# Reordering of the setup stage and the first two graph units: projection banks and timing, transposes, y scaling, stage splits and column sums across the PE, ACT, DVE and Pool programs

A Trainium2 kernel in raw Bass, reviewed for correctness before it was run.

## The reference

~~~python
import numpy as np
import jax
import jax.numpy as jnp
def _softmax(x, axis=-1):
    return jax.nn.softmax(x, axis=axis)
def _gelu(x):
    return jax.nn.gelu(x, approximate=True)
def _silu(x):
    return jax.nn.silu(x)
def _sigmoid(x):
    return jax.nn.sigmoid(x)
def _layernorm(x, axis=-1, eps=1e-05):
    m = jnp.mean(x, axis=axis, keepdims=True)
    v = jnp.var(x, axis=axis, keepdims=True)
    return (x - m) / jnp.sqrt(v + eps)
def _scatter_add(tgt, idx, src, axis=0):
    return tgt.at[idx].add(src)
def _segment_sum(src, seg, n):
    return jax.ops.segment_sum(src, seg, n)
kernel_name = 'mk_adj_ffn_d1_adj_r2_8a59fe'
def setup_inputs(seed: int=0):
    np.random.seed(seed)
    _w = jnp.asarray
    def _rec_inputs():
        import jax
        import jax.numpy as jnp
        _gk = jax.random.key(seed)
        x = 7.22e-05 + 1 * jax.random.normal(jax.random.fold_in(_gk, 1), (8, 2048, 128), jnp.float32)
        _w = (1.0 + jnp.arange(2048, dtype=jnp.float32)) ** (-0.5)
        _w = _w / _w.mean()
        _pij = jnp.clip(0.00390625 * _w[:, None] * _w[None, :], 0.0, 1.0)
        _a = jax.random.uniform(jax.random.fold_in(_gk, 2), (2048, 2048)) < _pij
        _a = jnp.logical_or(_a, jnp.swapaxes(_a, -1, -2))
        _a = jnp.logical_or(_a, jnp.eye(2048, dtype=bool))
        _af = _a.astype(jnp.float32)
        _af = _af * jax.random.uniform(jax.random.fold_in(_gk, 3), (2048, 2048), jnp.float32, 0.05, 0.119748)
        adj = _af
        return (x, adj)
    x, adj = _rec_inputs()
    def _L0_gnn_setup():
        import jax, jax.numpy as jnp
        import numpy as np
        B, N, F_IN, F_OUT = (8, 2048, 128, 128)
        key = jax.random.key(seed)
        k1, k2, k3 = jax.random.split(key, 3)
        H = jax.random.normal(k1, (B, N, F_IN), dtype=jnp.float32)
        W = jax.random.normal(k2, (F_IN, F_OUT), dtype=jnp.float32) * (1.0 / np.sqrt(F_IN))
        A = jax.random.normal(k3, (N, N), dtype=jnp.float32) * (1.414 * np.sqrt(2.0 / (N + N)))
        return {'H': H, 'W': W, 'A': A}
    _L0_gnn_all = _L0_gnn_setup()
    _L0_gnn_in = {k: v for k, v in _L0_gnn_all.items() if k in ('W',)}
    del _L0_gnn_all
    def _L0_ffn_setup():
        import jax, jax.numpy as jnp
        import numpy as np
        NUM_EXPERTS = 8
        TOP_K = 2
        B, S, D = (8, 4096, 128)
        def _moe(tokens, router_w, w1, b1, w2, b2):
            N = tokens.shape[0]
            E = router_w.shape[0]
            logits = tokens.astype(jnp.float32) @ router_w.astype(jnp.float32).T
            probs = jax.nn.softmax(logits, axis=-1)
            rw, re = jax.lax.top_k(probs, TOP_K)
            if TOP_K > 1:
                rw = rw / jnp.maximum(rw.sum(-1, keepdims=True), 1e-12)
            rw = rw.astype(tokens.dtype)
            combine = jnp.zeros((N, E), tokens.dtype).at[jnp.arange(N)[:, None], re].set(rw)
            out = tokens
            for e in range(E):
                h = jax.nn.gelu(tokens @ w1[e] + b1[e], approximate=False)
                y = h @ w2[e] + b2[e]
                out = out + combine[:, e:e + 1] * y
            return out
        key = jax.random.key(seed)
        ks = jax.random.split(key, 4)
        scale = 1.0 / np.sqrt(D).astype(np.float32)
        return {'input_embeddings': jax.random.normal(ks[0], (B, S, D), jnp.float32), 'router_w': jax.random.normal(ks[1], (NUM_EXPERTS, D), jnp.float32) * scale, 'w1': jax.random.normal(ks[2], (NUM_EXPERTS, D, D), jnp.float32) * scale, 'b1': jnp.zeros((NUM_EXPERTS, D), jnp.float32), 'w2': jax.random.normal(ks[3], (NUM_EXPERTS, D, D), jnp.float32) * scale, 'b2': jnp.zeros((NUM_EXPERTS, D), jnp.float32)}
    _L0_ffn_all = _L0_ffn_setup()
    _L0_ffn_in = {k: v for k, v in _L0_ffn_all.items() if k in ('router_w', 'w1', 'b1', 'w2', 'b2')}
    del _L0_ffn_all
    return {'x': x, 'adj': adj, 'L0_gnn_W': _L0_gnn_in['W'], 'L0_ffn_router_w': _L0_ffn_in['router_w'], 'L0_ffn_w1': _L0_ffn_in['w1'], 'L0_ffn_b1': _L0_ffn_in['b1'], 'L0_ffn_w2': _L0_ffn_in['w2'], 'L0_ffn_b2': _L0_ffn_in['b2']}
def reference(x, adj, L0_gnn_W, L0_ffn_router_w, L0_ffn_w1, L0_ffn_b1, L0_ffn_w2, L0_ffn_b2):
    import jax
    import jax.numpy as jnp
    def _L0_gnn_ref(H, W, A):
        import jax, jax.numpy as jnp
        import numpy as np
        B, N, F_IN, F_OUT = (8, 2048, 128, 128)
        HW = jnp.einsum('bnf,fo->bno', H, W)
        A_norm = jax.nn.relu((A + A.T) * 0.5)
        D = jnp.sum(A_norm, axis=1)
        D_safe = jnp.where(D > 0, D, 1.0)
        d_inv_sqrt = jnp.where(D > 0, D_safe ** (-0.5), 0.0)
        DAD = d_inv_sqrt[:, None] * A_norm * d_inv_sqrt[None, :]
        L_norm = jnp.eye(N, dtype=H.dtype) - DAD
        out = jnp.einsum('nm,bmo->bno', L_norm, HW)
        return jax.nn.relu(out)
    def _L0_ffn_ref(input_embeddings, router_w, w1, b1, w2, b2):
        import jax, jax.numpy as jnp
        import numpy as np
        NUM_EXPERTS = 8
        TOP_K = 2
        B, S, D = (8, 4096, 128)
        def _moe(tokens, router_w, w1, b1, w2, b2):
            N = tokens.shape[0]
            E = router_w.shape[0]
            logits = tokens.astype(jnp.float32) @ router_w.astype(jnp.float32).T
            probs = jax.nn.softmax(logits, axis=-1)
            rw, re = jax.lax.top_k(probs, TOP_K)
            if TOP_K > 1:
                rw = rw / jnp.maximum(rw.sum(-1, keepdims=True), 1e-12)
            rw = rw.astype(tokens.dtype)
            combine = jnp.zeros((N, E), tokens.dtype).at[jnp.arange(N)[:, None], re].set(rw)
            out = tokens
            for e in range(E):
                h = jax.nn.gelu(tokens @ w1[e] + b1[e], approximate=False)
                y = h @ w2[e] + b2[e]
                out = out + combine[:, e:e + 1] * y
            return out
        b, s, d = input_embeddings.shape
        tokens = input_embeddings.reshape(b * s, d)
        return _moe(tokens, router_w, w1, b1, w2, b2).reshape(b, s, d)
    x = x + _L0_gnn_ref(_layernorm(x, axis=-1), L0_gnn_W, adj)
    x = x + _L0_ffn_ref(_layernorm(x, axis=-1), L0_ffn_router_w, L0_ffn_w1, L0_ffn_b1, L0_ffn_w2, L0_ffn_b2)
    return x
_drawn_inputs = setup_inputs
def setup_inputs(seed=0):
    import zlib
    import numpy as np
    out = dict(_drawn_inputs(seed))
    spreads = {'L0_ffn_b1': (0.0, 0.354), 'L0_ffn_b2': (0.0, 0.1)}
    factors = {}
    for name, (base, spread) in spreads.items():
        noise = np.random.default_rng([zlib.crc32(name.encode()), seed]).standard_normal(out[name].shape)
        drawn = base * np.exp(spread * noise) if base else spread * noise
        out[name] = jnp.asarray(drawn.astype(out[name].dtype))
    for name, factor in factors.items():
        out[name] = (out[name] * factor).astype(out[name].dtype)
    return out
~~~

## The kernel before

This version passed the check below.

Parts that the change does not touch are left out, as marked.

~~~python
import concourse.bass as bass
from concourse import mybir
from contextlib import ExitStack
FP32 = mybir.dt.float32
FP32R = mybir.dt.float32r
ALU = mybir.AluOpType
ACT = mybir.ActivationFunctionType
AX = mybir.AxisListType
P = 128
class Plan:
    pass
def wait(eng, semaphore, n):
    if not isinstance(n, int) or n > 0:
        eng.wait_ge(semaphore, n)
def block(m, k):
    return 16 * k + m if k < 8 else 16 * m + k - 120
def gnn_moe_kernel(nc, x, adj, gnn_w, router_w, w1, b1, w2, b2, out):
    B, N, D = x.shape
    E = router_w.shape[0]
    MB = N // P
    CW = 512
    Q = CW // P
    U = 2 * MB
# ... lines 24 to 28 left out
    v.s_dram = nc.dram_tensor("s_scratch", (MB, P, 2, MB, P), FP32, kind="Internal").ap()
    v.z_dram = nc.dram_tensor("z_scratch", (U, P, 2, CW), FP32, kind="Internal").ap()
    v.c_dram = nc.dram_tensor("c_scratch", (U, 3 * E, CW), FP32, kind="Internal").ap()
    v.res_dram = nc.dram_tensor("res_scratch", (U, P, CW), FP32, kind="Internal").ap()
# ... lines 33 to 35 left out
    with ctx:
# ... lines 37 to 47 left out
        def sem(name):
            return ctx.enter_context(nc.semaphore(name))
        v.banks = [ctx.enter_context(nc.psum_tensor(f"bank{i}", [P, 512], FP32)) for i in range(8)]
# ... lines 51 to 78 left out
        ends = [0, 0, 0]
        for i, start in enumerate((y0_at, misc, stage_at[1])):
            at = [start]
            v.low[i] = sb(f"low{i}", [P, N], FP32, at)
# ... lines 83 to 119 left out
        T = v.T = 4 * Q
# ... lines 121 to 158 left out
        R = v.R = 4
# ... lines 160 to 179 left out
                setup.tensor(pe)
                graph.tensor(pe)
                experts.tensor(pe)
            @block_.scalar
            def _(act):
                setup.scalar(act)
                graph.scalar(act)
                experts.scalar(act)
            @block_.vector
            def _(dve):
                setup.vector(dve)
                graph.vector(dve)
                experts.vector(dve)
def project_program(nc, sem, v):
    Q, CW, MB = v.Q, v.CW, v.MB
    BANK = [3 if k in (0, 2, 4, 6) else 6 if k in (12, 14) else 5 for k in range(v.U)]
    ps_x, ps_p = v.banks[4], [v.banks[b] for b in BANK]
    pr = Plan()
    x_in = [sem(f"x_in{i}") for i in range(6)]
    w_mean_done = sem("w_mean_done")
    w_centred = sem("w_centred")
    pr.x_mv_done = x_mv_done = sem("x_mv_done")
    x_var_done = sem("x_var_done")
    x_rstd_done = sem("x_rstd_done")
    y_scale_done = sem("y_scale_done")
    pr.xt_turned = xt_turned = sem("xt_turned")
    pr.xt_copied = xt_copied = sem("xt_copied")
    hw_done = sem("hw_done")
    pr.hw_kept = hw_kept = sem("hw_kept")
    hw_scaled = sem("hw_scaled")
    KEPT_RAW = pr.KEPT_RAW = 4
# ... lines 211 to 213 left out
    def place(k):
        return (0, MB - 1 - k) if k < MB else (1, k - MB)
    SLOT = [k % 4 if k < 12 else (0, 1, 5, 4)[k - 12] if k < MB else k % 2 for k in range(v.U)]
    def slot(k):
# ... lines 218 to 232 left out
    def centre_w(dve):
        dve.wait_ge(w_mean_done, 1)
        dve.tensor_tensor(out=v.gnn_w_sb[:, :], in0=v.gnn_w_sb[:, :], in1=ps_p[1][:, 0:P],
                          op=ALU.subtract).then_inc(w_centred, 1)
    def statistics(dve, k):
        raw = v.x_raw[slot(k)]
        dve.wait_ge(x_in[slot(k)], loads_until(k))
# ... lines 240 to 245 left out
        dve.wait_ge(x_mv_done, k + 1)
        dve.tensor_reduce(out=v.x_var[:, k, :], in_=v.x_mv[:, :, 1:3], axis=AX.X, op=ALU.add).then_inc(x_var_done, 1)
    def invert(pool, ks):
        a, b = ks[0], ks[-1] + 1
# ... lines 250 to 253 left out
    def scale_kept(pool, k):
        _, m = place(k)
        pool.wait_ge(x_rstd_done, k + 1)
        pool.wait_ge(hw_kept, k + 1)
        hw = v.hw0[:, m, :].rearrange("p (q f) -> p q f", f=P)
        pool.tensor_tensor(out=hw, in0=hw, in1=v.x_rstd[:, k, :, None].to_broadcast([P, Q, P]),
                           op=ALU.mult).then_inc(hw_scaled, 1)
    def wait_scaled(eng, k):
        eng.wait_ge(hw_scaled, min(k + 1, KEPT_RAW))
        if k >= KEPT_RAW:
            eng.wait_ge(hw_kept, k + 1)
    def scale_by_d(pool, k):
        _, m = place(k)
        pool.wait_ge(x_rstd_done, k + 1)
        pool.tensor_scalar(v.y_scale[:, m, :], v.x_rstd[:, k, :], v.d_inv[:, m:m + 1], None,
                           ALU.mult).then_inc(y_scale_done, 1)
    def turn_x(pe, k):
        pe.wait_ge(x_in[slot(k)], loads_until(k))
        wait(pe, xt_copied, k)
# ... lines 273 to 275 left out
    def copy_x(act, k):
        act.wait_ge(xt_turned, k + 1)
        wait(act, hw_done, k - 1)
        act.activation(v.x_t[k % 2][:, :], ps_x[:, :], ACT.Copy).then_inc(xt_copied, 1)
    def project(pe, k):
        pe.wait_ge(xt_copied, k + 1)
        if k == 0:
            pe.wait_ge(w_centred, 1)
        elif k <= MB:
            wait(pe, hw_kept, last_before(BANK, k))
        else:
            pe.wait_ge(y1_made, k - MB)
        for q in range(Q):
            last = pe.matmul(ps_p[k][:, q * P:(q + 1) * P], v.x_t[k % 2][:, q * P:(q + 1) * P], v.gnn_w_sb[:, :],
                             start=True, stop=True)
        last.then_inc(hw_done, 1)
    def keep(act, k):
        _, m = place(k)
        act.wait_ge(hw_done, k + 1)
        if k < KEPT_RAW:
            act.activation(v.hw0[:, m, :], ps_p[k][:, :], ACT.Copy).then_inc(hw_kept, 1)
        else:
            act.wait_ge(x_rstd_done, k + 1)
            for q in range(Q):
                last = act.activation(v.hw0[:, m, q * P:(q + 1) * P], ps_p[k][:, q * P:(q + 1) * P], ACT.Identity,
                                      scale=v.x_rstd[:, k, q:q + 1])
            last.then_inc(hw_kept, 1)
    def scale(dve, k):
        _, m = place(k)
        staged = MB - 1 - (128 - 8 * m) // 17
        dve.wait_ge(v.st.hi_made, v.st.ops_before[staged + 1])
        dve.wait_ge(v.st.s_turned, v.st.groups_before[staged + 1])
        dve.wait_ge(v.st.lo_made, v.st.ops_before[staged + 1])
        dve.wait_ge(hw_done, k + 1)
        dve.wait_ge(y_scale_done, m + 1)
# ... lines 311 to 317 left out
    def low(dve, k):
        _, m = place(k)
        dve.wait_ge(y1_hi_done, m + 1)
        dve.tensor_tensor(out=v.y1[m][:, 1, :], in0=v.y1_whole[m][:, :],
                          in1=v.y1[m][:, 0, :].bitcast(FP32), op=ALU.subtract).then_inc(y1_lo_done, 1)
    pr.load, pr.average_w, pr.centre_w, pr.statistics, pr.invert = load, average_w, centre_w, statistics, invert
    pr.scale_kept, pr.scale_by_d, pr.turn_x, pr.copy_x, pr.project = scale_kept, scale_by_d, turn_x, copy_x, project
    pr.keep, pr.scale, pr.high, pr.low, pr.wait_scaled = keep, scale, high, low, wait_scaled
    return pr
def stage_program(nc, sem, v):
    MB, Q = v.MB, v.Q
# ... lines 329 to 345 left out
    FIRST = [(0, 0), (0, 1), (0, None), (1, None), (1, 0), (1, 1), (0, 2), (1, 2), (0, 3), (1, 3)]
# ... lines 347 to 363 left out
    def diagonal(dve, u):
# ... lines 365 to 367 left out
        dve.scalar_tensor_tensor(out=v.s_tri[:, b, :], in0=v.ident[:, :], scalar=v.deg_neg[:, n:n + 1],
                                 in1=v.s_tri[:, b, :], op0=ALU.mult, op1=ALU.add).then_inc(diag_done, 1)
    def high_direct(act, u):
        n = column(u)
        act.wait_ge(diag_done, u + 1)
# ... lines 373 to 376 left out
        act.activation(v.stage[u % 2][:, 0, n:MB, :], direct(u), ACT.Copy).then_inc(hi_made, 1)
    def low_direct(dve, u):
        n = column(u)
        dve.wait_ge(hi_made, ops_with(u, None))
        dve.tensor_tensor(out=v.stage[u % 2][:, 1, n:MB, :], in0=direct(u),
                          in1=v.stage[u % 2][:, 0, n:MB, :].bitcast(FP32), op=ALU.subtract).then_inc(lo_made, 1)
    def turn_group(pe, u, g):
        n, G = column(u), turn_index(u, g)
        a, b = blocks(u, g)
        if G >= 2:
            pe.wait_ge(lo_made, ops_with(*part_turned[G - 2]))
        for m in range(a, b):
            i = m - a
            last = pe.transpose(ps_t[G % 2][:, i * P:(i + 1) * P], v.s_tri[:, block(n, m), :], v.ident[:, :])
        last.then_inc(s_turned, 1)
    def high_group(act, u, g):
        G = turn_index(u, g)
# ... lines 394 to 397 left out
    def low_group(dve, u, g):
        G = turn_index(u, g)
        a, b = blocks(u, g)
        dve.wait_ge(hi_made, ops_with(u, g))
        dve.tensor_tensor(out=v.stage[u % 2][:, 1, a:b, :].rearrange("p m f -> p (m f)"),
                          in0=ps_t[G % 2][:, 0:(b - a) * P],
                          in1=v.stage[u % 2][:, 0, a:b, :].rearrange("p m f -> p (m f)").bitcast(FP32),
                          op=ALU.subtract).then_inc(lo_made, 1)
    st.n_groups, st.diagonal, st.high_direct, st.low_direct = n_groups, diagonal, high_direct, low_direct
    st.turn_group, st.high_group, st.low_group = turn_group, high_group, low_group
    return st
def setup_stage(nc, sem, v):
    E, MB, CW, Q, N = v.E, v.MB, v.CW, v.Q, v.N
# ... lines 411 to 427 left out
    ROWS = list(range(MB - 1, -1, -1))
    SET = [r % 3 if r < 8 else 3 + (r - 8) % 6 for r in range(MB)]
    HALVES = [(2, 0), (2, 1), (0, 0), (0, 1), (1, 0), (1, 1)]
    FREED_BY = [None, None, None, 0, 1, 2, 3, 4, 5, 5, 6, 6, 7, 7, 8, 9]
    low = low + [v.low[i][:, h * N // 2:(h + 1) * N // 2] for i, h in HALVES]
    up = up + [v.up[i][:, h * MB // 2:h * MB // 2 + MB // 2 - 1, :] for i, h in HALVES]
    PARTS = [(8, 16), (0, 8)]
    STEPS = 5
    LAST = 9
    ROWS_APART = 12
    JOBS = [2, 2, 2, 2, 0, 0, 0, 1, 1, 1, 1, 0, 0, 0, 0, 0]
    EARLY = sum(JOBS)
    job_first = [sum(JOBS[:r]) for r in range(MB + 1)]
    def ps_a(n):
        return v.banks[(0, 1, 6)[n % 3] if n < 36 else (1, 6)[n % 2]]
    v.acc_free = 34
    ps_d = [v.banks[7], v.banks[7]]
    def n_groups(j):
        return j // Q + 1
    first_group = [sum(n_groups(j) for j in ROWS[:r]) for r in range(MB + 1)]
    v.all_groups = first_group[MB]
    v.until_tenth = first_group[11]
# ... lines 450 to 455 left out
    st = v.st = stage_program(nc, sem, v)
    def jobs(r):
        return range(job_first[r], job_first[r + 1]) if 0 <= r < MB else range(0)
    def row_part(j, a, b):
        if a < 8:
            return s_tri[:, 16 * a + j:16 * (b - 1) + j + 1:16, :]
        return s_tri[:, 16 * j + a - 120:16 * j + b - 120, :]
    def sync(sp):
        for r, j in enumerate(ROWS):
            s = SET[r]
            for k in jobs(r):
                pr.load(sp, k)
            if r >= 3:
                sp.wait_ge(summed, first_group[FREED_BY[r] + 1])
            sp.dma_start(low[s][:, 0:(j + 1) * P], v.adj[j * P:(j + 1) * P, 0:(j + 1) * P]).then_inc(low_in[s], 16)
            if j:
                sp.dma_start(up[s][:, 0:j, :],
                             v.adj[0:j * P, j * P:(j + 1) * P].rearrange("(i p) n -> p i n", p=P)).then_inc(up_in[s], 16)
        for k in range(EARLY, MB):
            pr.load(sp, k)
    def gpsimd(pool):
# ... lines 477 to 484 left out
        pool.affine_select(out=ident[:, :], in_=ident[:, :], compare_op=ALU.not_equal, fill=1.0,
                           base=0, pattern=[[-1, P]], channel_multiplier=1).then_inc(consts_made, 1)
        def add_columns(j):
            pool.wait_ge(relued, until_row(j))
            wait(pool, col_added, 14 - j)
            for a, b in ((0, min(j, 8)), (8, j)):
                if b > a:
                    into = v.col_sum[:, a:b, :]
                    held = row_part(MB - 1, a, b) if j == MB - 2 else into
                    last = pool.tensor_tensor(out=into, in0=held, in1=row_part(j, a, b), op=ALU.add)
            last.then_inc(col_added, 1)
        def root(p):
            a, b = PARTS[p]
            pool.wait_ge(deg_step, STEPS * p + 4)
            pool.tensor_tensor(out=v.d_inv[:, a:b], in0=v.deg_safe[:, a:b], in1=v.neg_half[:, a:b],
                               op=ALU.pow).then_inc(d_ready, 1)
        for r, j in enumerate(ROWS):
            if r < 4:
                pr.invert(pool, jobs(r))
            for k in jobs(r - 1):
                if k < pr.KEPT_RAW:
                    pr.scale_kept(pool, k)
            if r >= 4 and jobs(r):
                pr.invert(pool, jobs(r))
            if LAST <= j <= MB - 2:
                add_columns(j)
            if r == 9:
                root(0)
        pr.invert(pool, [EARLY])
        root(1)
        for k in range(EARLY + 1, MB):
            pr.invert(pool, [k])
    def scalar(act):
        act.dma_start(v.gnn_w_sb[:, :], v.gnn_w).then_inc(small_in, 16)
        with nc.allow_non_contiguous_dma(reason="small transposed constants"):
            act.dma_start(v.rwt_sb[:, :], v.router_w.rearrange("e d -> d e")).then_inc(small_in, 16)
            act.dma_start(v.b1_sb[:, :], v.b1.rearrange("e h -> h e")).then_inc(small_in, 16)
        def relu(r, j, g):
            n = first_group[r] + g
            act.wait_ge(summed, n + 1)
            row = row_part(j, Q * g, min(Q * g + Q, j + 1))
            act.activation(row, row, ACT.Relu, accum_out=v.deg_low[:, j, g:g + 1]).then_inc(relued, 1)
        def y_high(m):
            act.wait_ge(d_ready, part_of(m) + 1)
            pr.wait_scaled(act, MB - 1 - m)
            if m < 8:
                act.wait_ge(summed, first_group[12])
            act.activation(v.y0_hi[:, m, :], v.hw0[:, m, :], ACT.Identity,
                           scale=v.d_inv[:, m:m + 1]).then_inc(y_hi_done, 1)
        act.wait_ge(zeroed, 1)
        for r, j in enumerate(ROWS[:ROWS_APART]):
            for k in jobs(r):
                pr.copy_x(act, k)
            for g in range(n_groups(j)):
                relu(r, j, g)
            for k in [k - 1 for k in jobs(r) if k] if r < 4 else [7] if r == 4 else [r] if r >= 8 else []:
                pr.keep(act, k)
            if r in (5, 6):
                st.high_group(act, 0, r - 5)
            if r == 10:
                st.high_direct(act, 0)
                y_high(15)
                y_high(14)
        y_high(13)
        y_high(12)
        relu(12, 3, 0)
        y_high(11)
        relu(13, 2, 0)
        y_high(10)
        relu(14, 1, 0)
        y_high(9)
        relu(15, 0, 0)
        st.high_direct(act, 1)
        st.high_group(act, 1, 0)
        y_high(8)
        st.high_group(act, 1, 1)
        pr.copy_x(act, 12)
        act.wait_ge(pr.xt_turned, EARLY)
        act.wait_ge(pr.x_mv_done, EARLY)
        st.high_group(act, 0, 2)
        y_high(7)
        pr.keep(act, 12)
        pr.copy_x(act, 13)
        y_high(6)
        st.high_group(act, 1, 2)
        pr.keep(act, 13)
        pr.copy_x(act, 14)
        y_high(5)
        y_high(4)
        st.high_group(act, 0, 3)
        pr.keep(act, 14)
        pr.copy_x(act, 15)
        y_high(3)
        st.high_group(act, 1, 3)
        pr.keep(act, 15)
        y_high(2)
        y_high(1)
        y_high(0)
    def tensor(pe):
        pe.wait_ge(consts_made, 6 + E)
        def turn(r, j, g):
            n = first_group[r] + g
            s = SET[r]
            if g == 0:
                same = [i for i in range(r + 1) if SET[i] == s]
                pe.wait_ge(low_in[s], 16 * len(same))
                if j:
                    pe.wait_ge(up_in[s], 16 * len([i for i in same if ROWS[i]]))
            if n >= 36:
                pe.wait_ge(summed, n - 1)
            elif n >= 3:
                pe.wait_ge(summed, n - 2)
            for k in range(Q * g, min(Q * g + Q, j + 1)):
                src = up[s][:, k, :] if k < j else low[s][:, j * P:(j + 1) * P]
                i = k - Q * g
                last = pe.transpose(ps_a(n)[:, i * P:(i + 1) * P], src, ident[:, :])
            last.then_inc(turned, 1)
        def column_sum(k):
            if k == MB - 2:
                column = s_tri[:, block(MB - 1, k), :]
                pe.wait_ge(relued, until_row(MB - 1))
            else:
                column = v.col_sum[:, k, :]
                wait(pe, col_added, min(14 - k, 14))
            pe.matmul(ps_d[part_of(k)][:, k:k + 1], column, v.one_col[:, :], start=True, stop=True).then_inc(col_done, 1)
        pe.wait_ge(small_in, 16 * v.small_loads)
        pr.average_w(pe)
        for r, j in enumerate(ROWS[:ROWS_APART]):
            for k in jobs(r):
                pr.turn_x(pe, k)
                if k and k != 8:
                    pr.project(pe, k - 1)
            if r in (4, 11):
                pr.project(pe, 7 if r == 4 else 11)
            for g in range(n_groups(j)):
                turn(r, j, g)
            if r == 5:
                pe.wait_ge(relued, until_row(MB - 1))
                st.turn_group(pe, 0, 0)
            if r == 6:
                pe.wait_ge(pr.hw_kept, 7)
                st.turn_group(pe, 0, 1)
                for k in (15, 14, 13, 12):
                    column_sum(k)
            if r == 8:
                for k in (11, 10, 9, 8):
                    column_sum(k)
        v.column_sum, v.turn_last = column_sum, turn
    def vector(dve):
        dve.memset(v.deg_low[:, :, :], 0.0).then_inc(zeroed, 1)
        dve.memset(v.x_mv[:, :, 2:3], v.EPS).then_inc(zeroed, 1)
        dve.wait_ge(zeroed, 2)
        def add(r, j, g):
            n = first_group[r] + g
            s = SET[r]
            dve.wait_ge(turned, n + 1)
            a, b = Q * g, min(Q * g + Q, j + 1)
            dve.tensor_tensor(out=row_part(j, a, b),
                              in0=ps_a(n)[:, 0:(b - a) * P].rearrange("p (a f) -> p a f", f=P),
                              in1=low[s][:, a * P:b * P].rearrange("p (a f) -> p a f", f=P),
                              op=ALU.add).then_inc(summed, 1)
        def add_columns(j):
            dve.wait_ge(relued, until_row(j))
            dve.wait_ge(col_added, 14 - j)
            into = v.col_sum[:, 0:j, :]
            dve.tensor_tensor(out=into, in0=into, in1=row_part(j, 0, j), op=ALU.add).then_inc(col_added, 1)
        def degrees(p):
            a, b = PARTS[p]
            first = STEPS * p
            dve.wait_ge(relued, until_row(a))
            dve.tensor_reduce(out=v.deg_row[:, a:b], in_=v.deg_low[:, a:b, :], axis=AX.X, op=ALU.add).then_inc(deg_step, 1)
            dve.wait_ge(deg_step, first + 1)
            dve.wait_ge(col_done, MB - a)
            dve.tensor_tensor(out=v.deg_raw[:, a:b], in0=ps_d[p][:, a:b], in1=v.deg_row[:, a:b], op=ALU.add).then_inc(deg_step, 1)
            dve.wait_ge(deg_step, first + 2)
            dve.tensor_scalar(v.deg_none[:, a:b], v.deg_raw[:, a:b], 0.0, None, ALU.is_le).then_inc(deg_step, 1)
            dve.wait_ge(deg_step, first + 3)
            dve.scalar_tensor_tensor(out=v.deg_safe[:, a:b], in0=v.deg_raw[:, a:b], scalar=0.5, in1=v.deg_none[:, a:b],
                                     op0=ALU.mult, op1=ALU.add).then_inc(deg_step, 1)
            dve.wait_ge(deg_step, first + 4)
            dve.tensor_scalar(v.deg_neg[:, a:b], v.deg_safe[:, a:b], -2.0, None, ALU.mult).then_inc(deg_step, 1)
        def outward():
            dve.wait_ge(d_ready, len(PARTS))
            dve.tensor_scalar(v.d_out[:, :], v.d_inv[:, :], -0.5, None, ALU.mult).then_inc(d_out_made, 1)
        def y_low(m):
            dve.wait_ge(y_hi_done, MB - m)
            dve.scalar_tensor_tensor(out=v.y0_lo[:, m, :], in0=v.hw0[:, m, :], scalar=v.d_inv[:, m:m + 1],
                                     in1=v.y0_hi[:, m, :].bitcast(FP32), op0=ALU.mult,
                                     op1=ALU.subtract).then_inc(y_lo_done, 1)
        pr.centre_w(dve)
        for r, j in enumerate(ROWS[:ROWS_APART]):
            for k in jobs(r):
                pr.statistics(dve, k)
            for g in range(n_groups(j)):
                add(r, j, g)
            if r in (5, 6):
                st.low_group(dve, 0, r - 5)
            if r == 8:
                degrees(0)
                for u in range(2):
                    st.diagonal(dve, u)
            if r == 9:
                add_columns(8)
            if r == 10:
                st.low_direct(dve, 0)
                y_low(15)
                y_low(14)
        y_low(13)
        y_low(12)
        add_columns(7)
        add(12, 3, 0)
        y_low(11)
        add_columns(6)
        add(13, 2, 0)
        y_low(10)
        add_columns(5)
        add(14, 1, 0)
        y_low(9)
        add_columns(4)
        add(15, 0, 0)
        st.low_direct(dve, 1)
        st.low_group(dve, 1, 0)
        y_low(8)
        add_columns(3)
        add_columns(2)
        add_columns(1)
        st.low_group(dve, 1, 1)
        pr.statistics(dve, 12)
        degrees(1)
        st.low_group(dve, 0, 2)
        y_low(7)
        pr.statistics(dve, 13)
        y_low(6)
        st.low_group(dve, 1, 2)
        pr.statistics(dve, 14)
        y_low(5)
        y_low(4)
        st.low_group(dve, 0, 3)
        pr.statistics(dve, 15)
        y_low(3)
        st.low_group(dve, 1, 3)
        y_low(2)
        y_low(1)
        outward()
        y_low(0)
    stage = Plan()
    stage.sync, stage.gpsimd, stage.tensor, stage.scalar, stage.vector = sync, gpsimd, tensor, scalar, vector
    return stage
def graph_stage(nc, sem, v):
    B, E, MB, CW, Q, U, T = v.B, v.E, v.MB, v.CW, v.Q, v.U, v.T
    ident, pr, st = v.ident, v.pr, v.st
    acc = [v.banks[0], v.banks[1]]
    ps_z, ps_r = v.banks[6], v.banks[7]
    acc_done = st.acc_done
    stage_in = [sem(f"stage_in{i}") for i in range(2)]
# ... lines 740 to 770 left out
    STEPS_A, STEPS_B = 11, 6
    STEPS = STEPS_A + STEPS_B
    def half(u):
        return u // MB
    def node_block(u):
        return MB - 1 - u if u < MB else u - MB
    def unit(u):
        return MB * half(u) + node_block(u)
    def jobs(u):
        return [MB + 2 * (u - 8), MB + 2 * (u - 8) + 1] if 8 <= u < MB else []
    def store_gates(eng, batch):
        eng.wait_ge(gate_turned, batch + 1)
        for i in range(4):
            eng.dma_start(v.c_dram[unit(4 * batch + i)],
                          v.gate_x[32 * i:32 * i + 3 * E, :, :].rearrange("e t c -> e (t c)")).then_inc(
                              gate_last if batch == U // 4 - 1 else gate_out[half(4 * batch)], 16)
    diagonal = v.router[:, :, :].rearrange("p i c -> p (i c)").rearrange("p (i c) -> p i c", c=P + 32)
    each_router, each_rest = diagonal[:, :, 0:E], diagonal[:, :, E:2 * E]
    LATE = [[], [], [0], [1, 2]] + [[u - 1] for u in range(4, U)]
    def landed(eng, sems, u):
        if u > MB:
            eng.wait_ge(sems[1], 16 * (u - MB))
        elif u > 0:
            eng.wait_ge(sems[0], 16 * u)
    def sync(sp):
        def store_stage(u):
            sp.wait_ge(st.lo_made, st.ops_until[u])
            sp.dma_start(v.s_dram[node_block(u)], v.stage[u % 2][:, :, :, :].bitcast(FP32)).then_inc(st.stage_out[u % 2], 16)
        def load_stage(n):
# ... lines 800 to 816 left out
        for u in range(U):
# ... lines 818 to 821 left out
            load_x(u)
            for k in jobs(u + 1):
                pr.load(sp, k)
            if u == MB + 4:
# ... lines 826 to 837 left out
    def tensor(pe):
# ... lines 839 to 844 left out
        def route(u):
            i = u % 4
            pe.wait_ge(z_hi_done, u + 1)
            pe.wait_ge(z_lo_done, u + 1)
            if u == 0:
                pe.wait_ge(router_hi, 1)
                pe.wait_ge(router_lo, 1)
            if i == 0:
                wait(pe, logits_turned, u // 4)
            pe.matmul(ps_r[:, :], v.router[:, i, :], v.z_hl[:, 0, :], start=(i == 0), stop=False)
            pe.matmul(ps_r[:, :], v.router[:, i, :], v.z_hl[:, 1, :], start=False, stop=(i == 3)).then_inc(logits_done, 1)
        ROUTE_AT = 4
        def between(u, i):
            ks = jobs(u)
            groups = range(st.n_groups(u + 1)) if u + 1 < MB else range(0)
            if i == 2:
                if ks:
                    pr.turn_x(pe, ks[0])
                for g in groups[0:2]:
                    st.turn_group(pe, u + 1, g)
            if ks and i == 6:
                pr.project(pe, ks[0])
                pr.turn_x(pe, ks[1])
            if ks and i == 9:
                pr.project(pe, ks[1])
            if i == 12:
                if u > 2:
                    turn_z(u - 1)
                for g in groups[2:4]:
                    st.turn_group(pe, u + 1, g)
            if u > 3 and i == ROUTE_AT:
                route(u - 2)
# ... lines 877 to 880 left out
            if u == 3 and i == 3:
                turn_z(1)
            if u == 3 and i == 11:
                route(1)
        def products(u, m, s, out, i):
            h = half(u)
            y_hi, y_lo = (v.y0_hi[:, m, :], v.y0_lo[:, m, :]) if h == 0 else (v.y1[m][:, 0, :], v.y1[m][:, 1, :])
            s_hi, s_lo = v.stage[s][:, 0, m, :], v.stage[s][:, 1, m, :]
            pe.matmul(out[:, :], s_hi, y_hi, start=(i == 0), stop=False)
            pe.matmul(out[:, :], s_hi, y_lo, start=False, stop=False)
            last = pe.matmul(out[:, :], s_lo, y_hi, start=False, stop=(i == MB - 1))
            if i == MB - 1:
                last.then_inc(acc_done, 1)
        def after_first(u, m):
            if u == 0 and m >= 8:
                if m == 14:
                    v.turn_last(12, 3, 0)
                if m == 12:
                    v.turn_last(13, 2, 0)
                if m == 11:
                    v.turn_last(14, 1, 0)
                    st.turn_group(pe, 1, 0)
                    st.turn_group(pe, 1, 1)
                if m == 10:
                    v.turn_last(15, 0, 0)
            elif m >= 8:
                if m == 15:
                    pr.turn_x(pe, 12)
                if m == 13:
                    for k in range(7, -1, -1):
                        v.column_sum(k)
                if m == 12:
                    pr.project(pe, 12)
                    pr.turn_x(pe, 13)
                if m == 11:
                    st.turn_group(pe, 0, 2)
                if m == 10:
                    pr.project(pe, 13)
                    pr.turn_x(pe, 14)
                if m == 9:
                    st.turn_group(pe, 1, 2)
            elif u == 0:
                if m == 7:
                    pr.project(pe, 14)
                    pr.turn_x(pe, 15)
                if m == 6:
                    st.turn_group(pe, 0, 3)
                if m == 5:
                    pr.project(pe, 15)
                if m == 4:
                    st.turn_group(pe, 1, 3)
            else:
                if m == 5:
                    st.turn_group(pe, 2, 0)
                    st.turn_group(pe, 2, 1)
                if m == 2:
                    st.turn_group(pe, 2, 2)
                    st.turn_group(pe, 2, 3)
        pe.wait_ge(v.summed, v.acc_free)
        for part in range(4):
            u = part % 2
            if part == 1:
                pe.wait_ge(v.summed, v.all_groups)
            if part == 2:
                pe.wait_ge(v.relued, v.all_groups)
            for m in range(MB - 1, 7, -1) if part < 2 else range(7, -1, -1):
                if u == 0:
                    pe.wait_ge(v.y_lo_done, MB - m)
                pe.wait_ge(st.lo_made, st.ops_for(u, m))
                products(u, m, u, acc[u], MB - 1 - m)
                after_first(u, m)
        for u in range(2, U):
            h = half(u)
            if h == 0:
                s = u % 2
                order = range(MB - 1, -1, -1)
            else:
                s = (u + 1) % 2
                if node_block(u) >= 2:
                    pe.wait_ge(stage_in[s], 16 * (node_block(u) // 2))
                order = range(MB)
            wait(pe, evicted, u - 1)
            out = acc[u % 2]
            for i, m in enumerate(order):
                if h == 0:
                    pe.wait_ge(st.lo_made, st.ops_for(u, m))
                if u == MB:
                    pe.wait_ge(pr.y1_lo_done, m + 1)
# ... lines 969 to 972 left out
    def scalar(act):
# ... lines 974 to 996 left out
        for u in range(U):
            ahead = u + 1 < MB
            ks = jobs(u)
            if u and u != 2:
                evict(u - 1)
            if ahead and u:
                st.high_direct(act, u + 1)
            for g in range(4):
                if (u, g) == (2, 2):
# ... lines 1006 to 1024 left out
    def gpsimd(pool):
        def finish_unit(u):
# ... lines 1027 to 1036 left out
            landed(pool, res_out, u)
            pool.tensor_tensor(out=v.res[:, :, :], in0=v.x1[:, :, :], in1=v.z[:, :, :], op=ALU.add).then_inc(res_done, 1)
        pool.wait_ge(v.summed, v.all_groups)
        pool.memset(v.router[:, :, :].bitcast(FP32), 0.0).then_inc(router_zeroed, 1)
# ... lines 1041 to 1049 left out
        for u in range(U):
            if u:
                finish_unit(u - 1)
            if jobs(u + 1):
                pr.invert(pool, jobs(u + 1))
                for k in jobs(u + 1):
                    pr.scale_by_d(pool, k)
            if u == MB + 4:
# ... lines 1058 to 1064 left out
    def vector(dve):
        def mid(u):
            dve.wait_ge(evicted, u + 1)
            dve.wait_ge(x_res_in, 16 * (u + 1))
            dve.tensor_tensor(out=v.x1[:, :, :], in0=v.x1[:, :, :], in1=v.x_res[:, :, :], op=ALU.add).then_inc(x1_done, 1)
            dve.wait_ge(x1_done, u + 1)
            for q in range(Q):
# ... lines 1072 to 1077 left out
            dve.wait_ge(mv_done, u + 1)
            dve.tensor_scalar(v.var_eps[:, :], v.mv[:, :, 1], v.EPS, None, ALU.add).then_inc(var_done, 1)
        def z_low(u):
            dve.wait_ge(z_hi_done, u + 1)
            dve.tensor_tensor(out=v.z_hl[:, 1, :], in0=ps_z[:, :], in1=v.z_hl[:, 0, :].bitcast(FP32),
                              op=ALU.subtract).then_inc(z_lo_done, 1)
        def turn_logits(batch):
# ... lines 1085 to 1088 left out
            dve.tensor_tensor(out=v.logits[:, :, :], in0=v.gate_parts[:, :, 0:E], in1=v.gate_parts[:, :, E:2 * E],
                              op=ALU.add).then_inc(logits_added, 1)
        def spread(t):
            return t[:, :, None].to_broadcast([P, T, E])
# ... lines 1093 to 1105 left out
        def first_of(batch, n):
# ... lines 1107 to 1116 left out
            if n == 0:
                dve.scalar_tensor_tensor(out=v.others[:, :, :], in0=chosen[:, :, :], scalar=-3.0e38, in1=values[:, :, :],
                                         op0=ALU.mult, op1=ALU.add).then_inc(route_step, 1)
                dve.wait_ge(route_step, k + 6)
        def add_picked(batch):
            first = STEPS * batch + STEPS_A
            dve.tensor_tensor(out=v.same[:, :, :], in0=v.is_1st[:, :, :], in1=v.is_2nd[:, :, :],
                              op=ALU.add).then_inc(route_step, 1)
            dve.wait_ge(exp_done, batch + 1)
            dve.tensor_reduce(out=v.sum_all[:, :], in_=v.expo[:, :, :], axis=AX.X, op=ALU.add)
# ... lines 1127 to 1129 left out
            dve.wait_ge(route_step, first + 2)
            dve.tensor_reduce(out=v.sum_top[:, :], in_=v.picked[:, :, :], axis=AX.X, op=ALU.add).then_inc(route_step, 1)
        def weigh(batch):
            first = STEPS * batch + STEPS_A
# ... lines 1134 to 1208 left out
def expert_stage(nc, sem, v):
    E, MB, CW, Q, U, R = v.E, v.MB, v.CW, v.Q, v.U, v.R
# ... lines 1211 to 1213 left out
    LAG = 3
    KNOWN = 8
# ... lines 1216 to 1240 left out
    HW = CW // 2
# ... lines 1242 to 1277 left out
    def load_unit(sp, h, s, u):
# ... lines 1279 to 1284 left out
        for half in range(2):
            first = half * E // 2
            wait(sp, gated_done, E * (u - 2) + first + E // 2 if not known else 0)
            sp.dma_start(v.c_all[s][:, first:first + E // 2, :],
                         unit_gates[:, first:first + E // 2, :].rearrange(
# ... lines 1290 to 1295 left out
        for rows, part in (((0, 2 * E), (E, 3 * E)), ((2 * E, 3 * E), (E, 2 * E))):
            sp.dma_start(v.c_parts[s][rows[0]:rows[1], :].bitcast(FP32),
                         unit_gates[:, part[0]:part[1], :].rearrange("a e n -> (a e) n")).then_inc(c_in[s], 16)
        wait(sp, fin_done, u - 1)
        sp.dma_start(v.r_e[s][:, :],
# ... lines 1301 to 1430 left out
    def vector(dve):
# ... lines 1432 to 1443 left out
        def finish(u, s):
            dve.wait_ge(o_turned, u + 1)
            dve.wait_ge(r_in[s], 8 * u + (16 - 8 * s))
            wait(dve, stored[s], 8 * u - 8 * s)
            dve.tensor_tensor(out=v.fin[s][:, :], in0=ps_t[:, :], in1=v.r_e[s][:, :], op=ALU.add).then_inc(fin_done, 1)
        def body(h, s, u):
            known = isinstance(u, int)
# ... lines 1451 to 1464 left out
        for i in range(2):
            dve.wait_ge(half_turned, i + 1)
            dve.tensor_tensor(out=v.fin[1][:, i * HW:(i + 1) * HW], in0=ps_half[i][:, 0:HW],
                              in1=v.r_e[1][:, i * HW:(i + 1) * HW], op=ALU.add).then_inc(half_done, 1)
    stage = Plan()
    stage.sync, stage.gpsimd, stage.tensor, stage.scalar, stage.vector = sync, gpsimd, tensor, scalar, vector
    return stage
_INS = ["x", "adj", "L0_gnn_W", "L0_ffn_router_w", "L0_ffn_w1", "L0_ffn_b1", "L0_ffn_w2", "L0_ffn_b2"]
def kernel(**inputs):
# ... lines 1474 to 1478 left out
    for name in _INS:
        a = np.ascontiguousarray(inputs[name])
        arrays[f"in_{name}"] = a
        args.append(nc.dram_tensor(f"in_{name}", a.shape, mybir.dt.from_np(a.dtype), kind="ExternalInput").ap())
    args.append(nc.dram_tensor("out", inputs["x"].shape, FP32, kind="ExternalOutput").ap())
# ... lines 1484 to 1487 left out
~~~

## The change

The change reschedules the end of setup and the first two output units so that the engines wait less on one another. Projections 8 and 10 move to bank 3, which is free between two stage transposes, so projections 8 to 10 can run and be kept in their own rows. The last four adjacency rows are turned between the first products of unit 0, and the scaling of y, the stage splits and the column sums are regrouped around them. The products of units 0 and 1 now alternate in pieces of eight, four and four blocks, with the remaining projections and transposes slotted between them.

~~~diff
--- before.py
+++ after.py
@@ -191,9 +191,9 @@
                 graph.vector(dve)
                 experts.vector(dve)
 def project_program(nc, sem, v):
     Q, CW, MB = v.Q, v.CW, v.MB
-    BANK = [3 if k in (0, 2, 4, 6) else 6 if k in (12, 14) else 5 for k in range(v.U)]
+    BANK = [3 if k in range(0, 12, 2) else 6 if k in (12, 14) else 5 for k in range(v.U)]
     ps_x, ps_p = v.banks[4], [v.banks[b] for b in BANK]
     pr = Plan()
     x_in = [sem(f"x_in{i}") for i in range(6)]
     w_mean_done = sem("w_mean_done")
@@ -497,9 +497,9 @@
             a, b = PARTS[p]
             pool.wait_ge(deg_step, STEPS * p + 4)
             pool.tensor_tensor(out=v.d_inv[:, a:b], in0=v.deg_safe[:, a:b], in1=v.neg_half[:, a:b],
                                op=ALU.pow).then_inc(d_ready, 1)
-        for r, j in enumerate(ROWS):
+        for r, j in enumerate(ROWS[:ROWS_APART]):
             if r < 4:
                 pr.invert(pool, jobs(r))
             for k in jobs(r - 1):
                 if k < pr.KEPT_RAW:
@@ -536,49 +536,41 @@
             for k in jobs(r):
                 pr.copy_x(act, k)
             for g in range(n_groups(j)):
                 relu(r, j, g)
-            for k in [k - 1 for k in jobs(r) if k] if r < 4 else [7] if r == 4 else [r] if r >= 8 else []:
+            for k in [k - 1 for k in jobs(r) if k] if r < 4 else [7] if r == 4 else [r + 1] if 7 <= r < 10 else []:
                 pr.keep(act, k)
             if r in (5, 6):
                 st.high_group(act, 0, r - 5)
-            if r == 10:
-                st.high_direct(act, 0)
-                y_high(15)
-                y_high(14)
-        y_high(13)
-        y_high(12)
-        relu(12, 3, 0)
-        y_high(11)
-        relu(13, 2, 0)
-        y_high(10)
-        relu(14, 1, 0)
-        y_high(9)
-        relu(15, 0, 0)
+        st.high_direct(act, 0)
+        for m in range(15, 7, -1):
+            y_high(m)
         st.high_direct(act, 1)
         st.high_group(act, 1, 0)
-        y_high(8)
         st.high_group(act, 1, 1)
+        for r in range(ROWS_APART, MB):
+            relu(r, MB - 1 - r, 0)
+        pr.keep(act, EARLY - 1)
         pr.copy_x(act, 12)
         act.wait_ge(pr.xt_turned, EARLY)
         act.wait_ge(pr.x_mv_done, EARLY)
         st.high_group(act, 0, 2)
         y_high(7)
+        y_high(6)
         pr.keep(act, 12)
         pr.copy_x(act, 13)
-        y_high(6)
         st.high_group(act, 1, 2)
+        y_high(5)
+        y_high(4)
         pr.keep(act, 13)
         pr.copy_x(act, 14)
-        y_high(5)
-        y_high(4)
         st.high_group(act, 0, 3)
+        y_high(3)
         pr.keep(act, 14)
         pr.copy_x(act, 15)
-        y_high(3)
         st.high_group(act, 1, 3)
+        y_high(2)
         pr.keep(act, 15)
-        y_high(2)
         y_high(1)
         y_high(0)
     def tensor(pe):
         pe.wait_ge(consts_made, 6 + E)
@@ -611,23 +603,27 @@
         pr.average_w(pe)
         for r, j in enumerate(ROWS[:ROWS_APART]):
             for k in jobs(r):
                 pr.turn_x(pe, k)
-                if k and k != 8:
+                if 0 < k < 8:
                     pr.project(pe, k - 1)
-            if r in (4, 11):
-                pr.project(pe, 7 if r == 4 else 11)
             for g in range(n_groups(j)):
                 turn(r, j, g)
+            if r == 4:
+                pr.project(pe, 7)
             if r == 5:
                 pe.wait_ge(relued, until_row(MB - 1))
                 st.turn_group(pe, 0, 0)
             if r == 6:
                 pe.wait_ge(pr.hw_kept, 7)
                 st.turn_group(pe, 0, 1)
                 for k in (15, 14, 13, 12):
                     column_sum(k)
-            if r == 8:
+            if r == 7:
+                pe.wait_ge(st.lo_made, 2)
+            if r >= 7 and jobs(r):
+                pr.project(pe, r + 1)
+            if r == 9:
                 for k in (11, 10, 9, 8):
                     column_sum(k)
         v.column_sum, v.turn_last = column_sum, turn
     def vector(dve):
@@ -676,53 +672,49 @@
             for k in jobs(r):
                 pr.statistics(dve, k)
             for g in range(n_groups(j)):
                 add(r, j, g)
-            if r in (5, 6):
-                st.low_group(dve, 0, r - 5)
-            if r == 8:
+            if r in (6, 7):
+                st.low_group(dve, 0, r - 6)
+            if r == 9:
                 degrees(0)
                 for u in range(2):
                     st.diagonal(dve, u)
-            if r == 9:
+            if r == 10:
                 add_columns(8)
-            if r == 10:
-                st.low_direct(dve, 0)
-                y_low(15)
-                y_low(14)
+            if r == 11:
+                add_columns(7)
+        st.low_direct(dve, 0)
+        y_low(15)
+        y_low(14)
+        add(12, 3, 0)
         y_low(13)
+        add(13, 2, 0)
         y_low(12)
-        add_columns(7)
-        add(12, 3, 0)
+        add(14, 1, 0)
         y_low(11)
-        add_columns(6)
-        add(13, 2, 0)
+        add(15, 0, 0)
         y_low(10)
-        add_columns(5)
-        add(14, 1, 0)
         y_low(9)
-        add_columns(4)
-        add(15, 0, 0)
+        y_low(8)
         st.low_direct(dve, 1)
         st.low_group(dve, 1, 0)
-        y_low(8)
-        add_columns(3)
-        add_columns(2)
-        add_columns(1)
         st.low_group(dve, 1, 1)
+        for j in range(6, 0, -1):
+            add_columns(j)
         pr.statistics(dve, 12)
         degrees(1)
         st.low_group(dve, 0, 2)
         y_low(7)
+        y_low(6)
         pr.statistics(dve, 13)
-        y_low(6)
         st.low_group(dve, 1, 2)
-        pr.statistics(dve, 14)
         y_low(5)
         y_low(4)
+        pr.statistics(dve, 14)
         st.low_group(dve, 0, 3)
+        y_low(3)
         pr.statistics(dve, 15)
-        y_low(3)
         st.low_group(dve, 1, 3)
         y_low(2)
         y_low(1)
         outward()
@@ -856,9 +848,12 @@
         ROUTE_AT = 4
         def between(u, i):
             ks = jobs(u)
             groups = range(st.n_groups(u + 1)) if u + 1 < MB else range(0)
-            if i == 2:
+            if u == 2 and i == 1:
+                st.turn_group(pe, 2, 2)
+                st.turn_group(pe, 2, 3)
+            if i == (5 if u == 2 else 2):
                 if ks:
                     pr.turn_x(pe, ks[0])
                 for g in groups[0:2]:
                     st.turn_group(pe, u + 1, g)
@@ -892,59 +887,54 @@
             if i == MB - 1:
                 last.then_inc(acc_done, 1)
         def after_first(u, m):
             if u == 0 and m >= 8:
+                if m in (15, 14, 13, 12):
+                    v.turn_last(27 - m, m - 12, 0)
+                if m == 11:
+                    st.turn_group(pe, 1, 0)
+                if m == 10:
+                    pe.wait_ge(pr.hw_kept, 11)
+                    st.turn_group(pe, 1, 1)
+            elif m >= 8:
                 if m == 14:
-                    v.turn_last(12, 3, 0)
+                    pr.project(pe, 11)
+                    pr.turn_x(pe, 12)
                 if m == 12:
-                    v.turn_last(13, 2, 0)
+                    st.turn_group(pe, 0, 2)
                 if m == 11:
-                    v.turn_last(14, 1, 0)
-                    st.turn_group(pe, 1, 0)
-                    st.turn_group(pe, 1, 1)
+                    pr.project(pe, 12)
+                    pr.turn_x(pe, 13)
                 if m == 10:
-                    v.turn_last(15, 0, 0)
-            elif m >= 8:
-                if m == 15:
-                    pr.turn_x(pe, 12)
-                if m == 13:
                     for k in range(7, -1, -1):
                         v.column_sum(k)
-                if m == 12:
-                    pr.project(pe, 12)
-                    pr.turn_x(pe, 13)
-                if m == 11:
-                    st.turn_group(pe, 0, 2)
-                if m == 10:
-                    pr.project(pe, 13)
-                    pr.turn_x(pe, 14)
                 if m == 9:
                     st.turn_group(pe, 1, 2)
             elif u == 0:
-                if m == 7:
+                if m == 6:
+                    pr.project(pe, 13)
+                    pr.turn_x(pe, 14)
+                if m == 4:
+                    st.turn_group(pe, 0, 3)
+                if m == 2:
+                    pr.project(pe, 15)
+            else:
+                if m == 6:
                     pr.project(pe, 14)
                     pr.turn_x(pe, 15)
-                if m == 6:
-                    st.turn_group(pe, 0, 3)
                 if m == 5:
-                    pr.project(pe, 15)
-                if m == 4:
                     st.turn_group(pe, 1, 3)
-            else:
-                if m == 5:
+                if m == 3:
                     st.turn_group(pe, 2, 0)
                     st.turn_group(pe, 2, 1)
-                if m == 2:
-                    st.turn_group(pe, 2, 2)
-                    st.turn_group(pe, 2, 3)
         pe.wait_ge(v.summed, v.acc_free)
-        for part in range(4):
+        for part, (a, b) in enumerate([(15, 8), (15, 8), (7, 4), (7, 4), (3, 0), (3, 0)]):
             u = part % 2
             if part == 1:
                 pe.wait_ge(v.summed, v.all_groups)
             if part == 2:
                 pe.wait_ge(v.relued, v.all_groups)
-            for m in range(MB - 1, 7, -1) if part < 2 else range(7, -1, -1):
+            for m in range(a, b - 1, -1):
                 if u == 0:
                     pe.wait_ge(v.y_lo_done, MB - m)
                 pe.wait_ge(st.lo_made, st.ops_for(u, m))
                 products(u, m, u, acc[u], MB - 1 - m)
~~~

## The check

The check is the build for the chip, then a run in the instruction-level simulator with its race detector on. The run must end, and the outputs must be finite and agree with the reference within bounds. The ways it can end:

A. it passes
B. a data race: two accesses to the same memory (SBUF, PSUM or DRAM) that nothing orders, a PSUM bank conflict among them
C. a semaphore race: a wait that different increments can meet, or an increment or clear that is not ordered with a wait and can change what the wait sees
D. deadlock or hang: instructions wait on each other for ever, whether the build finds the cycle, the simulator stops, or the run times out
E. NaN or inf turns up in an output or on the way
F. wrong values: finite, but they differ from the reference by more than the check allows
G. a read of memory that was never written or still holds another tile's data, or an access out of bounds
H. the build refuses the kernel: no space, an operand or instruction that the hardware rules do not allow, or a check of the builder such as low-precision accumulation
I. the chip stops the program with an error

## The review, before the run

**Count of projections on PE (least trust).** `JOBS = [2, 2, 2, 2, 0, 0, 0, 1, 1, 1, 1, 0, ...]` gives jobs(7)={8}, jobs(8)={9}, jobs(9)={10} and jobs(10)={11}.
- The new line `if r >= 7 and jobs(r): pr.project(pe, r + 1)` therefore fires at r = 7, 8, 9 and also 10, so `project(11)` is issued in the row loop.
- `after_first(1, 14)` issues `pr.project(pe, 11)` again.
- ACT's matching list stops earlier (`[r + 1] if 7 <= r < 10`) and keeps 11 once, through `pr.keep(act, EARLY - 1)`.

**First consequence: bank 5.** `keep(11)` waits `hw_done >= 12`, which the first `project(11)` already meets.
- The second `project(11)` waits only `xt_copied >= 12` and `hw_kept >= 10` (bank 5's previous user is 9). Part 1 adds `summed >= 40` and `lo_made >= 4`.
- None of these follows `keep(11)`, which stands on ACT after `relu(15)`. `copy_x(12)`, which needs the `turn_x(12)` behind the second projection, comes only after `keep(11)`.
- So PE writes bank 5 while ACT may be reading it. That is an unordered write and read of one PSUM bank.

**Second consequence: `hw_done` is one too high from then on.**
- `keep(12)` waits for 13, which the duplicate meets. It is still ordered by chance: `y_high(7)` needs `d_ready` 2, then `degrees(1)`, then `col_done` 16, and those column sums follow `project(12)` on PE.
- `keep(13)` waits for 14, now met by `project(12)`. `project(13)` is issued only after product (0, 6), and nothing before `keep(13)` on ACT waits for it. ACT may read bank 5 while it still holds projection 11, or while it is being written.
- `keep(14)`, `keep(15)` and the later `scale` waits inherit the same offset.

**Bank 3.** Projection 8 follows `pe.wait_ge(st.lo_made, 2)`, so both readers of turn (0,1) are done. Projection 10 waits for keep 8. Turn (1,1) waits `hw_kept >= 11`, so keep 10 is done. Safe.

**Banks 0, 1, 6.**
- Group 33 is the last user of bank 0, and `acc_free` is 34.
- Groups 36 to 39 alternate banks 1 and 6, with waits `summed >= n - 1`.
- Part 1 waits for all 40 before accumulating in bank 1, and projection 12 takes bank 6 after that. Safe.

**Turns 36–39 against DVE.** PE interleaves products 15, 14, 13, 12 with the turns. DVE runs y_low 15, 14, add 12, y_low 13, add 13, y_low 12, add 14, y_low 11, add 15. Every wait points backwards, so there is no cycle.

**Stage 1 over the old input buffers.** `high_group(1, 0)` and `high_group(1, 1)` now precede the last relus on ACT. They wait on turns that follow products 11 and 10, which need y_low 11 and y_low 10. Those stand after add 14 and add 15 respectively, so the overlaid inputs have been read. y_high below 8 keeps its `summed >= 36` guard.

**Stage order.** The high and low sequences still follow `FIRST`. PE waits on `lo_made` for turns 0 to 9 are all reachable.

**Column sums and degrees.** `col_added` gets 6 from Pool and 8 from DVE (8, 7, then 6 to 1), 14 in all. `degrees(0)` at r = 9 needs `col_done` 8, supplied by PE at r = 9. `degrees(1)` needs 16, supplied at (1, 10). No cycle.

**Pool loop cut to 12 rows.** Rows 12 to 15 had neither jobs nor column additions there, so nothing is lost.

**x_t reuse.** `copy_x(13)` also waits for `turn_x(13)`, which stands after the duplicate projection on PE. That buffer is safe.

**Hang, dtypes, shapes.** An extra increment only satisfies waits early, so it cannot hang the kernel. No operand shape or dtype changes. All increments of `hw_done` come from PE in program order, so the semaphore itself is not raced. The fault shows first as unordered PSUM accesses. Stale values would be the result if the detector let them through.

Chances: A 4%, B 86%, C 3%, D 2%, E 0.5%, F 3%, G 1%, H 0.3%, I 0.2%.
Forecast: B.

## The result

The version failed with a data race.

~~~text
PsumBankConflict: PSUM bank conflict (core 0): PE WRITE(bank5) and the earlier Activation READ(bank5) both use PSUM bank 5, partitions 0-31, and nothing orders them: the earlier instruction is Activation instruction #104 and engine PE is only synchronized with Activation instructions through #95. Two engines may not access one 2048-byte PSUM bank within the same 32-partition quadrant at the same time, reads included and whether or not their bytes overlap (here partitions 0-127 on Activation and 0-127 on PE): the bank is one single-ported RAM per partition and the hardware does not arbitrate. On trn2 the NEFF runs to completion and NRT reports TRAINIUM_NC_ERROR_TYPE_PSUM_COLLISION (NRT_EXEC_COMPLETED_WITH_ERR, code 1004), a colliding read can return corrupted data and a colliding Activation or DVE write is mostly dropped; measured for every pairing of a PE write, an Activation read or write and a DVE read or write in one block, clean across quadrants and across banks. Order the two with a semaphore wait, or put them on different banks. (neuron-cc's scheduler fences such pairs, in a pass concourse does not run; Tile serializes the accesses to each PSUM bank.)
Prior Instruction I-5524 : ACT Activation out=[dt.float32@hw0_95_set+2304:[[8192, 128], [1, 128]]] in=[dt.float32@bank5_set+256:[[512, 128], [1, 128]], 0, dt.float32@x_rstd_121_set+46:[[128, 128], [1, 1]], 0] func=ActivationFunctionType.Identity 
Current Instruction I-1874 :  PE Matmult wait:S[hw_kept]>=10 out=[dt.float32@bank5_set:[[512, 128], [1, 128]]] in=[dt.float32@gnn_w_sb_53_set:[[128, 128], [1, 128]], dt.float32@x_t1_117_set:[[512, 128], [1, 128]]] start_tensor_calc=True stop_tensor_calc=True tile_size=(128, 128) tile_position=(0, 0) 
~~~

## The repair

A later version passed the same check. Against the failing version:

~~~diff
--- before.py
+++ after.py
@@ -891,19 +891,18 @@
                 if m in (15, 14, 13, 12):
                     v.turn_last(27 - m, m - 12, 0)
                 if m == 11:
                     st.turn_group(pe, 1, 0)
                 if m == 10:
                     pe.wait_ge(pr.hw_kept, 11)
                     st.turn_group(pe, 1, 1)
             elif m >= 8:
                 if m == 14:
-                    pr.project(pe, 11)
                     pr.turn_x(pe, 12)
                 if m == 12:
                     st.turn_group(pe, 0, 2)
                 if m == 11:
                     pr.project(pe, 12)
                     pr.turn_x(pe, 13)
                 if m == 10:
                     for k in range(7, -1, -1):
                         v.column_sum(k)
~~~

## Why

**The fault.** `JOBS` gives `jobs(7)` to `jobs(10)` the units 8, 9, 10 and 11. The new lines `if r >= 7 and jobs(r):` and `pr.project(pe, r + 1)` therefore call `project(11)` at r = 10. The new branch for u = 1, `if m == 14:`, calls `pr.project(pe, 11)` again. The earlier version called it once, at r = 11. ACT keeps unit 11 once, with `pr.keep(act, EARLY - 1)`.

**The two instructions.**
- The prior instruction writes `hw0` at offset 2304 = 4 · 512 + 256, so m = 4, k = 11, q = 2. Its scale sits at 46 = 11 · 4 + 2, which agrees. It is the third activation of `keep(11)`, reading bank 5.
- The current instruction is a matmul into bank 5 at offset 0 from `x_t1`, waiting `hw_kept>=10`. Bank 5's user before unit 11 is unit 9, so this is q = 0 of a `project(11)`.
- `keep(11)` waits `hw_done >= 12`, which the first `project(11)` meets. A read by `keep(11)` that is already recorded makes this matmul the second call's.

**Why nothing orders them.**
- The second call sits after product (1, 14). PE's newest news of ACT there comes through `lo_made`, which leads back to `high_direct(1)`.
- After that instruction ACT has `high_group(1, 0)`, `high_group(1, 1)`, four relus and then `keep(11)`.
- If each group split is one instruction and waits are not counted, `high_direct(1)` as #95 puts q = 2 of `keep(11)` at 95 + 2 + 4 + 3 = 104. Those are the message's two numbers.
- Besides `xt_copied`, `project(11)` waits only for the previous user of the bank, unit 9. It has no term for its own unit's `keep`, because one call per unit is presumed.

**A second effect.** Each call increments `hw_done`, so the count stands one too high from then on. `keep(13)` waits for 14, which `project(12)` now meets. It could read bank 5 before or during `project(13)`. The run stopped earlier, so this is not run.

**The repair.** Its only change deletes `pr.project(pe, 11)` from `if m == 14:`. The call at r = 10 stays.
- Bank 5 is then written once for unit 11, before `keep(11)` can pass its wait.
- The next user, unit 13, waits for `hw_kept` of unit 11.
- `hw_done` again equals the number of units projected, which also closes the second effect.

This cures the cause, and that version passed. The rest of the rescheduling was left as it stood: bank 3 for units 8 and 10, the moved turns, y scalings, stage splits and column sums, and the pieces of eight, four and four. None of it needed a change for this check.

**Not settled.** The evidence does not show whether the two accesses overlapped in simulated time, nor whether the offset in `hw_done` would have spoilt the output. The duplicate multiplies the same `x_t[1]` and `gnn_w_sb`, so run strictly before or after the reads it would put the same numbers in the bank. Dropping the call at r = 10 and keeping the later one would also leave a single call; that is not run.

## On a chip

Yes, if the accesses meet in time. By the Trainium skill's page "PSUM — Partial Sum Buffer", a TensorE write and a ScalarE read in one bank and quadrant at once raise PSUM_COLLISION (status 1004), and the read mostly returns wrong data. From the code, the extra `hw_done` count could also let `keep(13)` read bank 5 too early; nothing shown measures either on this kernel.

## The review in hindsight

The review named the cause, the instruction pair and the letter. The deciding step was to expand `JOBS` into `jobs(7)` to `jobs(10)` and evaluate the new guard `r >= 7 and jobs(r)` trip by trip. That showed it "fires at r = 7, 8, 9 and also 10", while ACT's list stops with `7 <= r < 10`. Matching that against the explicit call in `after_first` gave two projections for one keep.

It then listed PE's waits (`xt_copied >= 12`, `hw_kept >= 10`, `summed >= 40`, `lo_made >= 4`) and found that none follows `keep(11)`. The tool's message says the same in numbers.

It also separated the bank conflict from the shifted `hw_done` count, and argued that an extra increment meets waits early and so cannot hang the kernel. That supported B over D. The repair removed just the duplicate, in line with its statement that the bank, stage and column-sum changes were safe. No real flaw shows.

## What to carry to other kernels

When calls move between a loop and hand-placed slots, list for each unit every call on each engine and check that producer and consumer counts match. Evaluate the loop's guard on its last trip, not only its first. A duplicate producer call can break two things: it rewrites a bank whose reader nothing makes it wait for, and it shifts a counting semaphore so that later waits pass early. Two calls that would write the same values can still conflict on a PSUM bank if a reader on another engine is not ordered with the second.
